# A change to a kernel

A Trainium2 kernel in Tile. Each change is traced through the code before it is run; then its result is given, and at the end why.

## The inputs

The reference program's inputs, by name, type and shape:

~~~text
L0_attn_x: float32 [1, 2048, 256]
L0_attn_W_qkv: float32 [256, 768]
L0_attn_W_o: float32 [256, 256]
L0_ffn_w_gate_up: float32 [2048, 256]
L0_ffn_w_proj: float32 [256, 1024]
L1_attn_Wq: float32 [256, 256]
L1_attn_bq: float32 [256]
L1_attn_Wk: float32 [256, 256]
L1_attn_bk: float32 [256]
L1_attn_Wv: float32 [256, 256]
L1_attn_bv: float32 [256]
L1_attn_Wo: float32 [256, 256]
L1_attn_bo: float32 [256]
L1_ffn_w_gate: float32 [256, 1024]
L1_ffn_w_up: float32 [256, 1024]
L1_ffn_w_down: float32 [1024, 256]
~~~

## The kernel

This version passes the check below. Parts that the changes do not touch are left out, as marked.

~~~python
from collections import deque
from contextlib import ExitStack
import ml_dtypes
import numpy as np
import concourse.bass as bass
import concourse.tile as tile
from concourse import mybir
from concourse._compat import with_exitstack
from concourse.masks import make_identity
F32 = mybir.dt.float32
BF16 = mybir.dt.bfloat16
AF = mybir.ActivationFunctionType
# ... lines 13 to 15 left out
P = 128
S = 2048
E = 256
DC = E // P
H = 16
D = E // H
SLOT = 32
G = 4
F = 1024
FC = F // P
# ... lines 26 to 31 stand in the diff
@with_exitstack
def macaron_kernel(ctx: ExitStack, tc: tile.TileContext, a, out):
    nc = tc.nc
    cpool = ctx.enter_context(tc.tile_pool(name="const", bufs=1))
    wpool = ctx.enter_context(tc.tile_pool(name="weights", bufs=1))
    xpool = ctx.enter_context(tc.tile_pool(name="x", bufs=1))
    ps2 = ctx.enter_context(tc.tile_pool(name="ps2", bufs=2, space=PSUM))
    ps3 = ctx.enter_context(tc.tile_pool(name="ps3", bufs=3, space=PSUM))
    ps1 = ctx.enter_context(tc.tile_pool(name="ps1", bufs=1, space=PSUM))
    def ps_pair(name):
        return ps2.tile([P, 2, CH], F32, tag="pair", name=name)
    def ps_one(name):
        return ps3.tile([P, CH], F32, tag="one", name=name)
    def ps_acc(name):
        return ps1.tile([P, CH], F32, tag="acc", name=name)
# ... lines 47 to 56 left out
    xs = [xpool.tile([P, DC, CH], F32, tag=f"x{c}", name=f"x{c}") for c in range(NCH)]
    xns = [xpool.tile([P, DC, CH], F32, tag=f"xn{c}", name=f"xn{c}") for c in range(NCH)]
# ... lines 59 to 62 left out
    ident = cpool.tile([P, P], F32, name="ident")
# ... lines 64 to 76 left out
    ones_m = cpool.tile([P, P], F32, name="ones_m")
    nc.vector.memset(ones_m, 1.0)
    eps_ln = cpool.tile([P, 1], F32, name="eps_ln")
    nc.vector.memset(eps_ln, 1e-5)
    eps_rms = cpool.tile([P, 1], F32, name="eps_rms")
    nc.vector.memset(eps_rms, 4 * float(np.finfo(np.float32).eps))
    lpool = ctx.enter_context(tc.tile_pool(name="ln", bufs=1))
    ffn0_scope = ExitStack()
    w0pool = ffn0_scope.enter_context(tc.tile_pool(name="weights0", bufs=1, side="right"))
    wgu0 = w0pool.tile([P, DC, 2 * F], F32, name="wgu0")
    wp0 = w0pool.tile([P, FC, E], F32, name="wp0")
    slope4 = w0pool.tile([P, H], F32, name="slope4")
# ... lines 89 to 91 left out
    block_of = w0pool.tile([P, P], BF16, name="block_of")
    later_block = w0pool.tile([P, P], BF16, name="later_block")
    raw_scope = ExitStack()
    rp = raw_scope.enter_context(tc.tile_pool(name="quant_raw", bufs=6))
    qp = raw_scope.enter_context(tc.tile_pool(name="quant", bufs=3))
    def quantize(i):
        if i < 4 * DC:
            n, dc = (0, 2, 1, 3)[i // DC], i % DC
            raw = rp.tile([P, 512], F32, tag="raw", name=f"raw{i}")
            nc.sync.dma_start(
                out=raw, in_=a["w_gu0"][dc * P : (dc + 1) * P, n * 512 : (n + 1) * 512]
            )
            dst = wgu0[:, dc, n * 512 : (n + 1) * 512]
        else:
            n = i - 4 * DC
            raw = rp.tile([P, 2, E], F32, tag="raw", name=f"raw{i}")
            nc.sync.dma_start(
                out=raw,
                in_=a["w_p0"][n * 2 * P : (n + 1) * 2 * P, :].rearrange("(fc p) d -> p fc d", p=P),
            )
            raw = raw.rearrange("p f d -> p (f d)")
            dst = wp0[:, 2 * n : 2 * n + 2, :].rearrange("p f d -> p (f d)")
        wb = qp.tile([P, 512], BF16, tag="wb", name=f"wb{i}")
        nc.vector.tensor_copy(wb, raw)
        aw = qp.tile([P, 512], BF16, tag="aw", name=f"aw{i}")
# ... lines 117 to 122 stand in the diff
        sc = qp.tile([P, 512], BF16, tag="sc", name=f"sc{i}")
        nc.vector.tensor_scalar(sc, ps, 1.0 / 64.0, 1e-8, ALU.mult, ALU.max)
        big = qp.tile([P, 512], BF16, tag="big", name=f"big{i}")
        nc.vector.scalar_tensor_tensor(big, sc, 257.0 / 512.0, aw, ALU.mult, ALU.is_lt)
        q = qp.tile([P, 512], BF16, tag="q", name=f"q{i}")
        nc.vector.tensor_tensor(q, big, sg, ALU.mult)
        wh = qp.tile([P, 512], BF16, tag="wh", name=f"wh{i}")
        nc.vector.tensor_tensor(wh, q, sc, ALU.mult)
# ... lines 131 to 137 stand in the diff
        wqkv = wpool.tile([P, DC, 3 * E], F32, tag="wqkv", name=f"wqkv{layer}")
        nc.sync.dma_start(out=wqkv, in_=a[f"w_qkv{layer}"].rearrange("(dc p) f -> p dc f", p=P))
        wo = wpool.tile([P, G // 2, E], F32, tag="wo", name=f"wo{layer}")
        nc.sync.dma_start(out=wo, in_=a[f"w_o{layer}"].rearrange("(q p) d -> p q d", p=P))
        return wqkv, wo
    background = deque()
# ... lines 144 to 154 stand in the diff
            x, xn = xs[c], xns[c]
            s = lpool.tile([P, CH], F32, tag="s", bufs=2, name=f"s_{name}")
            nc.gpsimd.tensor_tensor(s, x[:, 0, :], x[:, 1, :], ALU.add)
            yield
            pm = ps_one(f"pm_{name}")
            nc.tensor.matmul(pm, lhsT=mean_m, rhs=s, start=True, stop=True)
            xc = lpool.tile([P, DC, CH], F32, tag="xc", name=f"xc_{name}")
            nc.vector.tensor_tensor(
                xc, x, pm.unsqueeze(1).to_broadcast([P, DC, CH]), ALU.subtract
            )
            nc.scalar.activation(xn, xc, AF.Square)
            v = lpool.tile([P, CH], F32, tag="s", bufs=2, name=f"v_{name}")
            nc.gpsimd.tensor_tensor(v, xn[:, 0, :], xn[:, 1, :], ALU.add)
# ... lines 168 to 178 stand in the diff
    def gate_up(xn, wgu, f, name):
        pg = ps_pair(f"pg_{name}")
        for half in range(2):
            for dc in range(DC):
                nc.tensor.matmul(
                    pg[:, half, :],
                    lhsT=wgu[:, dc, half * F + f * P : half * F + (f + 1) * P],
                    rhs=xn[:, dc, :],
                    start=dc == 0,
# ... lines 188 to 196 stand in the diff
                rhs=h[:, f, :],
# ... lines 198 to 204 stand in the diff
        nc.scalar.activation(sl, pg[:, 0, :], AF.Silu)
        nc.vector.tensor_tensor(to, sl, pg[:, 1, :], ALU.mult)
    def steps0(c, h, hp, name):
        ss = hp.tile([P, CH], F32, tag="ss", bufs=2, name=f"ss_{name}")
        for f in range(FC):
            member(xns[c], wgu0, f, h[:, f, :], hp, name)
            if f == 0:
                nc.gpsimd.tensor_tensor(ss, h[:, f, :], h[:, f, :], ALU.mult)
            else:
                sq = hp.tile([P, CH], F32, tag="sq", bufs=2, name=f"sq_{name}_{f}")
                nc.scalar.activation(sq, h[:, f, :], AF.Square)
                nc.gpsimd.tensor_tensor(ss, ss, sq, ALU.add)
            yield
        return ss
# ... lines 219 to 230 stand in the diff
            yield
    def steps1(c, h, hp, name, sparse):
        for q in range(FC // 4):
            hr = hp.tile([P, 4, CH], F32, tag="hr", bufs=2, name=f"hr_{name}_{q}")
            for r in range(4):
                member(xns[c], w1[0], 4 * q + r, hr[:, r, :], hp, name)
                if r == 3:
                    sparse.append(sparsify(h[:, 4 * q : 4 * q + 4, :], hr, hp, f"{name}_{q}"))
                yield
    def sparsify(h, hr, hp, name):
        ab = hp.tile([P, 4, CH], F32, tag="ab", bufs=1, name=f"ab_{name}")
        nc.scalar.activation(ab, hr, AF.Abs)
        ge = hp.tile([P, 6, CH], BF16, tag="ge", bufs=2, name=f"ge_{name}")
        at = 0
        for m in range(3):
# ... lines 246 to 252 left out
            at += n
            if m == 0:
                yield
        ct = hp.tile([P, 4, CH], BF16, tag="ct", bufs=2, name=f"ct_{name}")
        nc.gpsimd.tensor_tensor(ct[:, 0, :], ge[:, 0, :], ge[:, 1, :], ALU.add)
        nc.gpsimd.tensor_tensor(ct[:, 0, :], ct[:, 0, :], ge[:, 2, :], ALU.add)
        nc.gpsimd.tensor_tensor(ct[:, 1, :], ge[:, 0, :], ge[:, 3, :], ALU.subtract)
        nc.gpsimd.tensor_tensor(ct[:, 1, :], ct[:, 1, :], ge[:, 4, :], ALU.subtract)
        yield
        nc.vector.tensor_tensor(ct[:, 2:4, :], ge[:, 1:3, :], ge[:, 3:5, :], ALU.add)
        nc.vector.tensor_tensor(ct[:, 2, :], ct[:, 2, :], ge[:, 5, :], ALU.subtract)
        nc.vector.tensor_tensor(ct[:, 3, :], ct[:, 3, :], ge[:, 5, :], ALU.add)
        bounds = ((2.0, ALU.is_ge), (-1.0, ALU.is_le), (0.0, ALU.is_le), (1.0, ALU.is_le))
# ... lines 266 to 332 stand in the diff
        VW = D + 1
        with ExitStack() as st:
            kv = st.enter_context(tc.tile_pool(name=f"kv{layer}", bufs=1))
            ap = st.enter_context(tc.tile_pool(name=f"at{layer}", bufs=2))
            kT = [
                kv.tile([P, G, CH], F32, tag=f"kT{c}", name=f"kT{layer}_{c}") for c in range(NCH)
            ]
            va = [
# ... lines 341 to 446 stand in the diff
                if n not in mxs:
# ... lines 448 to 464 stand in the diff
                    else:
                        junk = ap.tile(
                            [P, CH], BF16, tag="junk", bufs=1, name=f"jk{layer}_{n}_{t}_{hh}"
                        )
                        nc.vector.tensor_tensor_reduce(
                            out=junk[:, 0:w],
                            in0=pq,
                            in1=mask_w[:, CH - w : CH],
                            scale=1.0,
                            scalar=MASK,
                            op0=ALU.add,
# ... lines 476 to 510 stand in the diff
                kc, t = divmod(kb, T)
                lo = t * P if kc == c else 0
# ... lines 513 to 525 stand in the diff
                kc, t = divmod(kb, T)
                lo = t * P if kc == c else 0
# ... lines 528 to 540 stand in the diff
                    for i in range(2):
                        h = 4 * g + 2 * hp + i
                        nc.scalar.activation(
                            pT[:, i, lo:CH],
                            ps[:, i, lo:CH],
                            AF.Exp,
                            bias=alibi[:, h, off : off + 1],
                            scale=0.25,
                        )
                else:
                    nc.scalar.activation(pT[:, :, lo:CH], ps[:, :, lo:CH], AF.Exp, scale=0.25)
                if kc == c:
# ... lines 553 to 562 left out
            def av_part(n, kb, pTs, part):
                c, g = divmod(n, G)
                kc, t = divmod(kb, T)
                lo = t * P if kc == c else 0
# ... lines 567 to 604 left out
            def output(c, dc):
                po = ps_one(f"pwo{layer}_{c}_{dc}")
                for q in range(G // 2):
                    nc.tensor.matmul(
                        po,
                        lhsT=wo[:, q, dc * P : (dc + 1) * P],
                        rhs=zs[c][:, q, :],
                        start=q == 0,
                        stop=q == G // 2 - 1,
                    )
                if layer == 0:
                    nc.vector.tensor_tensor(xs[c][:, dc, :], po, xs[c][:, dc, :], ALU.add)
                else:
                    nc.vector.scalar_tensor_tensor(
# ... lines 619 to 643 stand in the diff
                later.append((now[0] + steps, fn, args))
            def run_due(all_of=False):
                while True:
                    due = [x for x in later if all_of or x[0] <= now[0]]
                    if not due:
# ... lines 649 to 674 stand in the diff
            last = None
            def turned(n):
                if n % 2 == 1:
                    c, q = divmod(n // 2, G // 2)
                    at(2, turn_back, c, q)
# ... lines 680 to 716 stand in the diff
            av_part(*last, 0)
            av_part(*last, 1)
            turned(last[0])
            run_due(all_of=True)
            background.extend(held)
            held.clear()
    def ending(c, stage):
        if stage == "f3":
            nc.sync.dma_start(
                out=out[:, c * CH : (c + 1) * CH].rearrange("(dc p) s -> p dc s", p=P), in_=xs[c]
# ... lines 727 to 740 stand in the diff
    for t, k in (
        (slope4, "slope4"), (base4, "base4"), (alibi, "alibi"), (jcol, "jcol"),
        (block_of, "block_of"), (later_block, "later_block"),
    ):
# ... lines 745 to 751 stand in the diff
    w1pool = ctx.enter_context(tc.tile_pool(name="weights1", bufs=1))
    wgu1 = w1pool.tile([P, DC, 2 * F], F32, name="wgu1")
    nc.sync.dma_start(out=wgu1, in_=a["w_gu1"].rearrange("(dc p) f -> p dc f", p=P))
    wd1 = w1pool.tile([P, FC, E], F32, name="wd1")
    nc.sync.dma_start(out=wd1, in_=a["w_d1"].rearrange("(fc p) d -> p fc d", p=P))
# ... lines 757 to 770 stand in the diff
    base = (np.arange(NCH) * CH + CH // 2).astype(f32)
    p = np.arange(P)[:, None, None]
    off = np.arange(T * NCH)[None, None, :]
    rel = (p + P * (off - (NCH - 1) * T) - CH // 2).astype(f32)
    theta = np.power(10000.0, -(np.arange(0, D, 2) / D)).astype(f32).repeat(2)
    angles = np.arange(S, dtype=f32)[:, None] * theta[None, :]
    sign = np.tile(np.array([-1.0, 1.0], f32), D // 2)
    b = np.arange(P)[:, None] % SLOT
    block = np.arange(P)[None, :] // SLOT
    block_of = (b == block).astype(ml_dtypes.bfloat16)
    later_block = np.where((b > block) & (b < P // SLOT), f32(MASK), f32(0))
    def by_tile(v):
        return np.ascontiguousarray(v.reshape(S // P, P, D).transpose(1, 0, 2))
    return {
        "block_of": block_of,
        "later_block": later_block.astype(ml_dtypes.bfloat16),
        "slope4": np.tile(4 * slopes, (P, 1)),
        "base4": np.tile((4 * slopes)[None, :] * base[:, None], (P, 1, 1)),
# ... lines 789 to 795 left out
def kernel(**inputs):
# ... lines 797 to 800 left out
    v = {k: np.asarray(x) for k, x in inputs.items()}
    def grouped(w):
        return w.reshape(FC // 4, P, 4, -1).transpose(0, 2, 1, 3).reshape(F, -1)
    arrays = {
        "xT": v["L0_attn_x"][0].T,
        "w_gu0": v["L0_ffn_w_gate_up"].T,
        "w_p0": v["L0_ffn_w_proj"].T,
        "w_qkv0": v["L0_attn_W_qkv"],
        "w_o0": _pairs(v["L0_attn_W_o"]),
        "w_gu1": np.concatenate(
            [grouped(v["L1_ffn_w_gate"].T).T, grouped(v["L1_ffn_w_up"].T).T], axis=1
        ),
        "w_d1": grouped(v["L1_ffn_w_down"]),
# ... lines 814 to 820 stand in the diff
    arrays.update(_constants())
    arrays = {f"in_{k}": np.ascontiguousarray(x) for k, x in arrays.items()}
    nc = _bacc.Bacc("TRN2", target_bir_lowering=False, num_devices=1)
    args = {
        k[3:]: nc.dram_tensor(k, x.shape, _mybir.dt.from_np(x.dtype), kind="ExternalInput").ap()
        for k, x in arrays.items()
    }
    out = nc.dram_tensor("out_dram", (E, S), F32, kind="ExternalOutput").ap()
# ... lines 829 to 831 left out
    return np.ascontiguousarray(r.results[0]["out_dram"].T)[None]
~~~

## The check

Each version is built for the chip and then run in the instruction-level simulator with its race detector on. The run must end, and the outputs must be finite and agree with the reference within bounds. A version can fail by a data race, a semaphore race, a deadlock, NaN or inf, wrong values, a read of memory that it has not written, or a refusal by the build. The simulator fills memory that was never written with NaN and refuses most reads of bytes that still belong to an earlier tile. Tile gives a tile its slot at its first write; tiles of one tag take their slots in the order in which the code first writes them, while other ready work may be reordered; a deadlock over slots is found when the kernel is built. The race detector takes semaphore waits and drains, with what follows from them, as order. Queue order serves between TensorE's matmuls and transposes, except in the row-tile case below; on another engine it does not order a compute instruction's write after an earlier compute instruction's read, whatever the distance. It also counts as data races, when nothing orders them, two engines on one PSUM bank and 32-partition quadrant, reads included; two matmuls from different row tiles of one tiling mode into one bank and quadrant; and two Pool instructions in which different Q7 cores both read or both write the same 16 partitions, the cores being counted from each operand's start partition. A wait on an engine's compute instruction covers its earlier compute instructions. Most reads of SBUF or PSUM bytes last written under another tensor's name are refused, padding included.

## Change 1, to the kernel above

~~~diff
--- before.py
+++ after.py
@@ -26,6 +26,8 @@
 CH = 512
 NCH = S // CH
 T = CH // P
+ORDER = (1, 2, 3, 0)
+HALF = 64
 MASK = -1.0e30
 RB = D
 RM = D + 1
@@ -117,6 +119,7 @@
         nc.scalar.activation(aw, wb, AF.Abs)
         sg = qp.tile([P, 512], BF16, tag="sg", name=f"sg{i}")
         nc.scalar.activation(sg, wb, AF.Sign)
+        yield
         ps = ps_one(f"psq{i}")
         nc.tensor.matmul(ps, lhsT=half_m, rhs=aw, start=True, stop=True)
         yield
@@ -131,7 +134,7 @@
         df = qp.tile([P, 512], BF16, tag="df", name=f"df{i}")
         nc.vector.tensor_tensor(df, wh, wb, ALU.subtract)
         wq = qp.tile([P, 512], BF16, tag="wq", name=f"wq{i}")
-        nc.vector.tensor_tensor(wq, wb, df, ALU.add)
+        nc.gpsimd.tensor_tensor(wq, wb, df, ALU.add)
         nc.scalar.copy(dst, wq)
         yield
     def load_attn(layer):
@@ -144,11 +147,25 @@
     held = deque()
     pending = [0] * NCH
     def pull():
-        if background and next(background[0], "end") == "end":
+        while background and next(background[0], "end") == "end":
             background.popleft()
     def ready(c):
         while pending[c]:
             pull()
+    def root(ps, eps, scale, name):
+        tt = lpool.tile([P, CH // SLOT, SLOT], F32, tag="tt", name=f"tt_{name}")
+        nc.vector.transpose(tt.rearrange("p b s -> p (b s)"), ps)
+        r = lpool.tile([P, CH // SLOT], F32, tag="r", bufs=2, name=f"r_{name}")
+        nc.scalar.activation(r, tt[:, :, 0], AF.Sqrt, bias=eps, scale=scale)
+        return r
+    def spread(r, name):
+        nc.vector.reciprocal(r, r)
+        sd = lpool.tile([P, CH], F32, tag="sd", bufs=2, name=f"sd_{name}")
+        nc.vector.transpose(
+            sd.rearrange("p (b s) -> p b s", s=SLOT),
+            r.unsqueeze(2).to_broadcast([P, CH // SLOT, SLOT]),
+        )
+        return sd
     def layernorm(c, name):
         pending[c] += 1
         def pieces():
@@ -168,11 +185,11 @@
             yield
             pv = ps_one(f"pv_{name}")
             nc.tensor.matmul(pv, lhsT=mean_m, rhs=v, start=True, stop=True)
-            sd = lpool.tile([P, CH], F32, tag="s", bufs=2, name=f"sd_{name}")
-            nc.scalar.activation(sd, pv, AF.Sqrt, bias=eps_ln)
-            nc.vector.reciprocal(sd, sd)
+            r = root(pv, eps_ln, 1.0, f"ln_{name}")
             yield
-            nc.vector.tensor_tensor(xn, xc, sd.unsqueeze(1).to_broadcast([P, DC, CH]), ALU.mult)
+            sd = spread(r, f"ln_{name}")
+            for dc in range(DC):
+                nc.gpsimd.tensor_tensor(xn[:, dc, :], xc[:, dc, :], sd, ALU.mult)
             pending[c] -= 1
             yield
         return pieces()
@@ -188,9 +205,8 @@
                     stop=dc == DC - 1,
                 )
         return pg
-    def down(h, w, dc, name):
-        po = ps_one(f"po_{name}_{dc}")
-        for f in range(FC):
+    def down(po, h, w, dc, fs):
+        for f in fs:
             nc.tensor.matmul(
                 po,
                 lhsT=w[:, f, dc * P : (dc + 1) * P],
@@ -198,7 +214,6 @@
                 start=f == 0,
                 stop=f == FC - 1,
             )
-        return po
     def member(xn, wgu, f, to, hp, name):
         pg = gate_up(xn, wgu, f, f"{name}_{f}")
         sl = hp.tile([P, CH], F32, tag="sl", bufs=2, name=f"sl_{name}_{f}")
@@ -219,12 +234,13 @@
     def tail0(c, h, ss, hp, name):
         pss = ps_one(f"pss_{name}")
         nc.tensor.matmul(pss, lhsT=ones_m, rhs=ss, start=True, stop=True)
-        inv = hp.tile([P, CH], F32, tag="inv", name=f"inv_{name}")
-        nc.scalar.activation(inv, pss, AF.Sqrt, bias=eps_rms, scale=4.0 / F)
-        nc.vector.reciprocal(inv, inv)
+        r = root(pss, eps_rms, 4.0 / F, f"rms_{name}")
+        yield
+        inv = spread(r, f"rms_{name}")
         yield
         for dc in range(DC):
-            po = down(h, wp0, dc, name)
+            po = ps_one(f"po_{name}_{dc}")
+            down(po, h, wp0, dc, range(FC))
             y = hp.tile([P, CH], F32, tag="y", bufs=2, name=f"y_{name}_{dc}")
             nc.vector.tensor_tensor(y, po, inv, ALU.mult)
             nc.gpsimd.tensor_tensor(xs[c][:, dc, :], y, xs[c][:, dc, :], ALU.add)
@@ -266,67 +282,60 @@
         for r in (2, 3, 0, 1):
             bound, op = bounds[r]
             nc.vector.scalar_tensor_tensor(h[:, r, :], ct[:, r, :], bound, hr[:, r, :], op, ALU.mult)
-            if r == 3:
+            if r == 2:
                 yield
         yield
-    def tail1(c, h, name):
-        yield
-        for dc in range(DC):
-            po = down(h, w1[1], dc, name)
-            nc.vector.scalar_tensor_tensor(
-                xs[c][:, dc, :], po, 0.5, xs[c][:, dc, :], ALU.mult, ALU.add
-            )
-            yield
+    def tail1(c, h, name, at_end):
+        pos = [ps_acc(f"po_{name}_0"), ps_one(f"po_{name}_1")]
+        for fs in (range(FC // 2), range(FC // 2, FC)) if at_end else (range(FC),):
+            for dc in range(DC):
+                down(pos[dc], h, w1[1], dc, fs)
+                if fs[-1] == FC - 1:
+                    nc.vector.scalar_tensor_tensor(
+                        xs[c][:, dc, :], pos[dc], 0.5, xs[c][:, dc, :], ALU.mult, ALU.add
+                    )
+                yield
     def feed_forwards(stages):
         with tc.tile_pool(name=f"ffn_{stages[0][1]}", bufs=1) as hp:
             tail = None
-            for s, (kind, stage) in enumerate(stages):
-                when = (0, 1, 3) if kind == 0 else (0, 2, 4)
-                for c in range(NCH):
+            sparse = deque()
+            for s, (kind, stage, order) in enumerate(stages):
+                for c in order:
                     ready(c)
                     name = f"{stage}_{c}"
                     h = hp.tile([P, FC, CH], F32, tag="h", bufs=2, name=f"h_{name}")
-                    sparse = deque()
                     if kind == 0:
                         work = steps0(c, h, hp, name)
                     else:
                         work = steps1(c, h, hp, name, sparse)
                     for f in range(FC):
                         next(work)
-                        if tail:
-                            if f in tail[0]:
-                                next(tail[1])
+                        if sparse and next(sparse[0], "end") == "end":
+                            sparse.popleft()
+                        if tail and f in tail[0]:
+                            next(tail[1])
                             if f == tail[0][-1]:
                                 tail[2]()
                                 tail = None
-                        for k in range(2):
-                            if sparse and next(sparse[0], "end") == "end":
-                                sparse.popleft()
-                        if quants:
-                            for k in range(2):
-                                next(quants[0])
-                            quants.popleft()
+                        quantize_on()
                         pull()
-                        if len(background) > 1 and not sparse:
-                            pull()
-                    if kind == 0:
-                        try:
-                            next(work)
-                        except StopIteration as end:
-                            rest = tail0(c, h, end.value, hp, name)
-                    else:
-                        rest = tail1(c, h, name)
-                    for p in sparse:
-                        for _ in p:
-                            pass
                     def done(c=c, s=s):
                         if s == len(stages) - 1:
                             ending(c, stages[s][1])
                         else:
                             background.append(layernorm(c, f"{stages[s + 1][1]}_{c}"))
-                    tail = (when, rest, done)
-            for _ in tail[1]:
-                pass
+                    if kind == 0:
+                        try:
+                            next(work)
+                        except StopIteration as end:
+                            tail = ((0, 1, 2, 4), tail0(c, h, end.value, hp, name), done)
+                    else:
+                        last = s == len(stages) - 1 and c == order[-1]
+                        tail = ((4, 5), tail1(c, h, name, last), done)
+            for k, _ in enumerate(tail[1]):
+                while k == 1 and sparse:
+                    if next(sparse[0], "end") == "end":
+                        sparse.popleft()
             tail[2]()
     def attention(layer, following):
         wqkv, wo = attn_w[layer]
@@ -341,106 +350,119 @@
                 kv.tile([P, T, H * VW + SLOT - VW], F32, tag=f"va{c}", name=f"va{layer}_{c}")
                 for c in range(NCH)
             ]
-            qtok = [
-                kv.tile([P, T, H, SLOT], F32, tag=f"qt{i}", name=f"qt{layer}_{i}") for i in range(2)
+            qtok = [kv.tile([P, H, SLOT], F32, tag=f"qt{i}", name=f"qt{layer}_{i}") for i in range(2)]
+            ktok = [kv.tile([P, H, SLOT], F32, tag=f"kt{i}", name=f"kt{layer}_{i}") for i in range(2)]
+            more_q = [
+                kv.tile([P, T, 4, SLOT], F32, tag=f"mq{i}", name=f"mq{layer}_{i}") for i in range(2)
             ]
-            ktok = [kv.tile([P, H, SLOT], F32, tag=f"kt{i}", name=f"kt{layer}_{i}") for i in range(2)]
+            for i in range(2):
+                nc.gpsimd.memset(ktok[i], 0.0)
+                nc.gpsimd.memset(ktok[i][:, :, RM : RM + 1], 1.0)
+            nc.gpsimd.memset(va[0], 1.0)
             for i in range(2):
                 nc.gpsimd.memset(qtok[i], 0.0)
-                nc.gpsimd.memset(ktok[i], 0.0)
-                nc.gpsimd.memset(ktok[i][:, :, RM : RM + 1], 1.0)
-            for c in range(NCH):
-                nc.gpsimd.memset(va[c], 1.0)
+                if layer == 0:
+                    nc.gpsimd.tensor_copy(qtok[i][:, :, RB], slope4)
+            nc.gpsimd.memset(va[1], 1.0)
+            for i in range(2):
+                nc.gpsimd.memset(more_q[i], 0.0)
+            nc.gpsimd.memset(va[2], 1.0)
+            nc.gpsimd.memset(va[3], 1.0)
             acc = ps_acc(f"pav{layer}")
             qTs = {}
             qMs = {}
             zts = {}
             zs = {}
-            def prep(c):
-                xn = xns[c]
-                qt = qtok[c % 2]
-                qT = ap.tile([P, G, CH], F32, tag="qT", bufs=2, name=f"qT{layer}_{c}")
-                qTs[c] = qT
-                nc.gpsimd.memset(qt[:, :, :, RM : RM + 1], 0.0)
-                if layer == 0:
-                    for t in range(T):
-                        nc.gpsimd.tensor_copy(qt[:, t, :, RB], slope4)
+            def project(c, t, lo, hi):
+                pp = ps_one(f"pp{layer}_{c}_{t}_{lo}")[:, 0 : hi - lo]
+                for dc in range(DC):
+                    nc.tensor.matmul(
+                        pp,
+                        lhsT=xns[c][:, dc, t * P : (t + 1) * P],
+                        rhs=wqkv[:, dc, lo:hi],
+                        start=dc == 0,
+                        stop=dc == DC - 1,
+                    )
+                return pp
+            def rotate(pp, lo, tt, to, name):
+                raw = ap.tile([P, H, D], F32, tag="rr", bufs=2, name=f"rr{name}")
+                nc.vector.tensor_tensor(
+                    raw,
+                    pp.rearrange("p (h d) -> p h d", d=D),
+                    b_qkv[:, lo : lo + E].rearrange("p (h d) -> p h d", d=D),
+                    ALU.add,
+                )
+                turned = ap.tile([P, H, D], F32, tag="rs", bufs=1, name=f"rs{name}")
+                for o in range(2):
+                    nc.gpsimd.tensor_tensor(
+                        turned[:, :, o::2],
+                        raw[:, :, 1 - o :: 2],
+                        sin_t[:, tt, o::2].unsqueeze(1).to_broadcast([P, H, D // 2]),
+                        ALU.mult,
+                    )
+                nc.vector.tensor_tensor(
+                    raw, raw, cos_t[:, tt, :].unsqueeze(1).to_broadcast([P, H, D]), ALU.mult
+                )
+                nc.gpsimd.tensor_tensor(to, raw, turned, ALU.add)
+            def turn(tok, to, name):
+                pt = ps_one(f"pt{name}").rearrange("p (g s) -> p g s", g=G)
+                for g in range(G):
+                    nc.tensor.transpose(
+                        pt[:, g, :],
+                        tok[:, 4 * g : 4 * g + 4, :].rearrange("p h s -> p (h s)"),
+                        ident,
+                    )
+                nc.scalar.copy(to, pt)
+            def prep_kv(c):
+                ready(c)
                 for t in range(T):
                     tt = c * T + t
                     kt = ktok[tt % 2]
-                    def project(lo, hi):
-                        pp = ps_one(f"pp{layer}_{tt}_{lo}")[:, 0 : hi - lo]
-                        for dc in range(DC):
-                            nc.tensor.matmul(
-                                pp,
-                                lhsT=xn[:, dc, t * P : (t + 1) * P],
-                                rhs=wqkv[:, dc, lo:hi],
-                                start=dc == 0,
-                                stop=layer == 0 and dc == DC - 1,
-                            )
-                        if layer == 1:
-                            nc.tensor.matmul(
-                                pp,
-                                lhsT=ones_m[0:1, :],
-                                rhs=b_qkv[:, lo:hi],
-                                start=False,
-                                stop=True,
-                            )
-                        return pp
-                    qk = project(0, 2 * E).rearrange("p (h d) -> p h d", d=D)
+                    pp = project(c, t, E, 3 * E)
+                    vs = va[c][:, t, 0 : H * VW].rearrange("p (h d) -> p h d", d=VW)[:, :, 0:D]
+                    pv = pp[:, E : 2 * E].rearrange("p (h d) -> p h d", d=D)
                     if layer == 0:
                         nc.gpsimd.tensor_copy(
                             kt[:, :, RB], jcol[:, tt : tt + 1].to_broadcast([P, H])
                         )
-                        nc.scalar.copy(qt[:, t, :, 0:D], qk[:, 0:H, :])
-                        nc.scalar.copy(kt[:, :, 0:D], qk[:, H : 2 * H, :])
+                        nc.scalar.copy(
+                            kt[:, :, 0:D], pp[:, 0:E].rearrange("p (h d) -> p h d", d=D)
+                        )
+                        nc.scalar.copy(vs, pv)
                     else:
-                        direct = ap.tile([P, 2 * H, D], F32, tag="rc", bufs=1, name=f"rc{tt}")
+                        rotate(pp[:, 0:E], E, tt, kt[:, :, 0:D], f"k{tt}")
                         nc.vector.tensor_tensor(
-                            direct,
-                            qk,
-                            cos_t[:, tt, :].unsqueeze(1).to_broadcast([P, 2 * H, D]),
-                            ALU.mult,
-                        )
-                        turned = ap.tile([P, 2 * H, D], F32, tag="rs", bufs=1, name=f"rs{tt}")
-                        for o in range(2):
-                            nc.vector.tensor_tensor(
-                                turned[:, :, o::2],
-                                qk[:, :, 1 - o :: 2],
-                                sin_t[:, tt, o::2].unsqueeze(1).to_broadcast([P, 2 * H, D // 2]),
-                                ALU.mult,
-                            )
-                        nc.gpsimd.tensor_tensor(
-                            kt[:, :, 0:D], direct[:, H:, :], turned[:, H:, :], ALU.add
-                        )
-                        nc.gpsimd.tensor_tensor(
-                            qt[:, t, :, 0:D], direct[:, 0:H, :], turned[:, 0:H, :], ALU.add
+                            vs,
+                            pv,
+                            b_qkv[:, 2 * E :].rearrange("p (h d) -> p h d", d=D),
+                            ALU.add,
                         )
                     yield
-                    pv = project(2 * E, 3 * E)
-                    nc.scalar.copy(
-                        va[c][:, t, 0 : H * VW].rearrange("p (h d) -> p h d", d=VW)[:, :, 0:D],
-                        pv.rearrange("p (h d) -> p h d", d=D),
-                    )
+                    if t > 0:
+                        turn(ktok[(tt - 1) % 2], kT[c][:, :, (t - 1) * P : t * P], f"k{layer}_{tt - 1}")
+                        yield
+                turn(kt, kT[c][:, :, (T - 1) * P :], f"k{layer}_{tt}")
+                done.add(("kv", c))
+                yield
+            def prep_q(c):
+                ready(c)
+                qT = ap.tile([P, G, CH], F32, tag="qT", bufs=2, name=f"qT{layer}_{c}")
+                qTs[c] = qT
+                for t in range(T):
+                    tt = c * T + t
+                    qt = qtok[tt % 2]
+                    pp = project(c, t, 0, E)
+                    if layer == 0:
+                        nc.scalar.copy(qt[:, :, 0:D], pp.rearrange("p (h d) -> p h d", d=D))
+                    else:
+                        rotate(pp, 0, tt, qt[:, :, 0:D], f"q{tt}")
                     yield
-                    pt = ps_one(f"ptk{layer}_{tt}").rearrange("p (g s) -> p g s", g=G)
-                    for g in range(G):
-                        nc.tensor.transpose(
-                            pt[:, g, :],
-                            kt[:, 4 * g : 4 * g + 4, :].rearrange("p h s -> p (h s)"),
-                            ident,
-                        )
-                    nc.scalar.copy(kT[c][:, :, t * P : (t + 1) * P], pt)
-                    yield
-                    pt = ps_one(f"ptq{layer}_{tt}").rearrange("p (g s) -> p g s", g=G)
-                    for g in range(G):
-                        nc.tensor.transpose(
-                            pt[:, g, :],
-                            qt[:, t, 4 * g : 4 * g + 4, :].rearrange("p h s -> p (h s)"),
-                            ident,
-                        )
-                    nc.scalar.copy(qT[:, :, t * P : (t + 1) * P], pt)
-                    yield
+                    if t > 0:
+                        turn(qtok[(tt - 1) % 2], qT[:, :, (t - 1) * P : t * P], f"q{layer}_{tt - 1}")
+                        yield
+                turn(qt, qT[:, :, (T - 1) * P :], f"q{layer}_{tt}")
+                done.add(("q", c))
+                yield
             mxs = {}
             def mx_unit(n, t, kc, slots):
                 c, g = divmod(n, G)
@@ -448,17 +470,17 @@
                     mxs[n] = ap.tile([P, T, 4, NCH], F32, tag="mx", name=f"mx{layer}_{n}")
                 mx = mxs[n]
                 w = (t + 1) * P if kc == c else CH
-                pqs = []
                 for hh in slots:
                     r0 = hh * SLOT
                     pq = ps_one(f"pq{layer}_{n}_{t}_{kc}_{hh}")[:, 0:w]
-                    nc.tensor.matmul(
-                        pq,
-                        lhsT=qTs[c][r0 : r0 + SLOT, g, t * P : (t + 1) * P],
-                        rhs=kT[kc][r0 : r0 + SLOT, g, 0:w],
-                        start=True,
-                        stop=True,
-                    )
+                    for m in range(0, P, HALF):
+                        nc.tensor.matmul(
+                            pq[m : m + HALF, :],
+                            lhsT=qTs[c][r0 : r0 + SLOT, g, t * P + m : t * P + m + HALF],
+                            rhs=kT[kc][r0 : r0 + SLOT, g, 0:w],
+                            start=True,
+                            stop=True,
+                        )
                     to = mx[:, t, hh, kc : kc + 1]
                     if kc < c:
                         nc.vector.tensor_reduce(to, pq, AX.X, ALU.max)
@@ -476,35 +498,41 @@
                             op1=ALU.max,
                             accum_out=to,
                         )
-            def mx_end(n):
+            def mx_end(n, k):
                 c, g = divmod(n, G)
                 hs = slice(4 * g, 4 * g + 4)
-                qt = qtok[c % 2]
+                mq = more_q[k % 2]
                 neg = ap.tile([P, T, 4], F32, tag="neg", name=f"neg{layer}_{n}")
                 nc.vector.tensor_reduce(
                     neg, mxs.pop(n)[:, :, :, 0 : c + 1], AX.X, ALU.max, negate=True
                 )
                 if layer == 0:
                     nc.gpsimd.tensor_tensor(
-                        qt[:, :, hs, RM],
+                        mq[:, :, :, RM],
                         neg,
                         base4[:, c, hs].unsqueeze(1).to_broadcast([P, T, 4]),
                         ALU.add,
                     )
-                    nc.gpsimd.memset(qt[:, :, hs, RB : RB + 1], 0.0)
+                    nc.gpsimd.tensor_scalar(
+                        mq[:, :, :, RB],
+                        slope4[:, hs].unsqueeze(1).to_broadcast([P, T, 4]),
+                        -1.0,
+                        None,
+                        ALU.mult,
+                    )
                 else:
-                    nc.gpsimd.tensor_copy(qt[:, :, hs, RM], neg)
-            def mx_turn(n):
+                    nc.gpsimd.tensor_copy(mq[:, :, :, RM], neg)
+            def mx_turn(n, k):
                 c, g = divmod(n, G)
                 pt = ps_one(f"ptm{layer}_{n}")
                 for t in range(T):
                     nc.tensor.transpose(
                         pt[:, t * P : (t + 1) * P],
-                        qtok[c % 2][:, t, 4 * g : 4 * g + 4, :].rearrange("p h s -> p (h s)"),
+                        more_q[k % 2][:, t, :, :].rearrange("p h s -> p (h s)"),
                         ident,
                     )
-                qM = ap.tile([P, CH], F32, tag="qM", bufs=3, name=f"qM{layer}_{n}")
-                nc.scalar.copy(qM, pt)
+                qM = ap.tile([P, CH], F32, tag="qM", bufs=2, name=f"qM{layer}_{n}")
+                nc.vector.tensor_tensor(qM, pt, qTs[c][:, g, :], ALU.add)
                 qMs[n] = qM
             def st_pair(n, kb, hp):
                 c, g = divmod(n, G)
@@ -513,13 +541,14 @@
                 ps = ps_pair(f"pst{layer}_{n}_{kb}_{hp}")
                 for i in range(2):
                     r0 = (2 * hp + i) * SLOT
-                    nc.tensor.matmul(
-                        ps[:, i, lo:CH],
-                        lhsT=kT[kc][r0 : r0 + SLOT, g, t * P : (t + 1) * P],
-                        rhs=qMs[n][r0 : r0 + SLOT, lo:CH],
-                        start=True,
-                        stop=not (layer == 0 and kc == c),
-                    )
+                    for m in range(0, P, HALF):
+                        nc.tensor.matmul(
+                            ps[m : m + HALF, i, lo:CH],
+                            lhsT=kT[kc][r0 : r0 + SLOT, g, t * P + m : t * P + m + HALF],
+                            rhs=qMs[n][r0 : r0 + SLOT, lo:CH],
+                            start=True,
+                            stop=not (layer == 0 and kc == c),
+                        )
                 return ps
             def exp_pair(n, kb, hp, ps):
                 c, g = divmod(n, G)
@@ -528,13 +557,14 @@
                 if layer == 0 and kc == c:
                     for i in range(2):
                         r0 = (2 * hp + i) * SLOT
-                        nc.tensor.matmul(
-                            ps[:, i, lo : lo + P],
-                            lhsT=block_of[r0 : r0 + SLOT, :],
-                            rhs=later_block[r0 : r0 + SLOT, :],
-                            start=False,
-                            stop=True,
-                        )
+                        for m in range(0, P, HALF):
+                            nc.tensor.matmul(
+                                ps[m : m + HALF, i, lo : lo + P],
+                                lhsT=block_of[r0 : r0 + SLOT, m : m + HALF],
+                                rhs=later_block[r0 : r0 + SLOT, :],
+                                start=False,
+                                stop=True,
+                            )
                 pT = ap.tile([P, 2, CH], F32, tag="pT", bufs=5, name=f"pT{layer}_{n}_{kb}_{hp}")
                 if layer == 0:
                     off = kb - c * T + (NCH - 1) * T
@@ -619,25 +649,34 @@
                         xs[c][:, dc, :], po, b_o[:, dc : dc + 1], xs[c][:, dc, :], ALU.add, ALU.add
                     )
                 if dc == DC - 1:
-                    (held if c else background).append(layernorm(c, f"{following}_{c}"))
-            NG = NCH * G
+                    (background if c == ORDER[0] else held).append(
+                        layernorm(c, f"{following}_{c}")
+                    )
+            groups = [c * G + g for c in ORDER for g in range(G)]
+            slots = []
+            first = []
+            for n in groups:
+                first.append(len(slots))
+                slots += [(n, kb) for kb in range((n // G + 1) * T)]
             LEAD = 3
-            mx_list = []
-            mx_cum = []
-            for n in range(NG):
-                c = n // G
-                mx_list += [(n, t, kc) for t in range(T) for kc in range(c + 1)]
-                mx_cum.append(len(mx_list))
-            at_list = []
-            at_cum = []
-            for n in range(NG):
-                at_cum.append(len(at_list))
-                at_list += [(n, kb) for kb in range((n // G + 1) * T)]
-            knots = [max(a - LEAD, -1) + 1e-6 * n for n, a in enumerate(at_cum)]
-            def target(i):
-                if i >= knots[-1]:
-                    return mx_cum[-1]
-                return int(np.interp(i, knots, mx_cum))
+            maxima = {}
+            def put(slot, k, t, kc):
+                maxima.setdefault(max(slot, -1), []).append((groups[k], k, t, kc))
+            c0 = ORDER[0]
+            for kc in range(c0):
+                for t in range(T):
+                    put(-1, 0, t, kc)
+            for t in range(T):
+                put(-1, 0, t, c0)
+            for k in range(1, len(groups)):
+                c = groups[k] // G
+                at0, width = first[k - 1] - LEAD, first[k] - first[k - 1]
+                for j, t in enumerate((2, 1, 0)):
+                    put(at0 + j, k, t, c)
+                full = [(t, kc) for kc in range(c) for t in range(T)]
+                for j, (t, kc) in enumerate(full):
+                    put(at0 + LEAD + j * (width - T) // len(full), k, t, kc)
+                put(at0 + width - 1, k, 3, c)
             later = []
             now = [0]
             def at(steps, fn, *args):
@@ -649,26 +688,36 @@
                         return
                     later.remove(due[0])
                     due[0][1](*due[0][2])
-            prepared = {}
-            def drain(c):
-                while c in prepared:
-                    if next(prepared[c], "end") == "end":
-                        del prepared[c]
-            pos = [0]
-            def mx_next(slots):
-                n, t, kc = mx_list[pos[0]]
-                drain(n // G)
-                mx_unit(n, t, kc, slots)
-                if 3 in slots:
-                    pos[0] += 1
-                    if pos[0] == mx_cum[n]:
-                        mx_end(n)
-                        at(1, mx_turn, n)
-            ready(0)
-            prepared[0] = prep(0)
-            drain(0)
-            while pos[0] < target(-1):
-                mx_next((0, 1, 2, 3))
+            done = set()
+            preps = deque()
+            def step():
+                while preps and next(preps[0], "end") == "end":
+                    preps.popleft()
+            def need(*what):
+                while what not in done:
+                    assert preps, what
+                    step()
+            left = {}
+            for units in maxima.values():
+                for u in units:
+                    left[u[0]] = left.get(u[0], 0) + 1
+            def mx_next(unit, heads):
+                n, k, t, kc = unit
+                need("q", n // G)
+                need("kv", kc)
+                mx_unit(n, t, kc, heads)
+                if 3 in heads:
+                    left[n] -= 1
+                    if not left[n]:
+                        mx_end(n, k)
+                        at(1, mx_turn, n, k)
+            preps.extend((prep_kv(0), prep_q(c0)))
+            need("q", c0)
+            preps.extend(prep_kv(c) for c in range(1, c0 + 1))
+            for unit in maxima[-1]:
+                step()
+                step()
+                mx_next(unit, (0, 1, 2, 3))
                 pull()
                 now[0] += 1
                 run_due()
@@ -680,37 +729,38 @@
                     if q == G // 2 - 1:
                         for dc in range(DC):
                             at(3 + dc, output, c, dc)
-            for i, (n, kb) in enumerate(at_list):
-                c, g = divmod(n, G)
-                if g == 0 and kb == 0 and c + 1 < NCH:
-                    ready(c + 1)
-                    prepared[c + 1] = prep(c + 1)
+            for i, (n, kb) in enumerate(slots):
+                c = n // G
+                if kb == 0 and n % G == 0:
+                    j = ORDER.index(c) + 1
+                    if j < NCH:
+                        if ORDER[j] > c:
+                            preps.append(prep_kv(ORDER[j]))
+                        preps.append(prep_q(ORDER[j]))
                 if n not in qMs:
                     run_due(all_of=True)
-                more = target(i) - pos[0]
-                rate = -(-16 // (3 * (c + 1) * T))
+                units = maxima.get(i, [])
                 pTs = [None, None]
                 ps = st_pair(n, kb, 1)
-                if more > 0:
-                    mx_next((0, 1))
+                if units:
+                    mx_next(units[0], (0, 1))
                 pTs[1] = exp_pair(n, kb, 1, ps)
                 if last:
                     av_part(*last, 0)
                 ps = st_pair(n, kb, 0)
-                if more > 0:
-                    mx_next((2, 3))
+                if units:
+                    mx_next(units[0], (2, 3))
                 pTs[0] = exp_pair(n, kb, 0, ps)
                 if last:
                     av_part(*last, 1)
                     if last[0] != n:
                         turned(last[0])
-                for _ in range(more - 1):
-                    mx_next((0, 1, 2, 3))
+                for unit in units[1:]:
+                    mx_next(unit, (0, 1, 2, 3))
                 run_due()
-                for _ in range(rate):
-                    if c + 1 in prepared and next(prepared[c + 1], "end") == "end":
-                        del prepared[c + 1]
-                if c + 1 not in prepared:
+                if preps and (c == c0 or i % 2):
+                    step()
+                else:
                     pull()
                 last = (n, kb, pTs)
                 now[0] += 1
@@ -727,14 +777,26 @@
             )
         else:
             background.append(layernorm(c, f"after_{stage}_{c}"))
+    def quantizer():
+        tiles = [quantize(i) for i in range(6 * DC)]
+        next(tiles[0])
+        next(tiles[1])
+        next(tiles[0])
+        for i, q in enumerate(tiles):
+            next(q)
+            if i + 1 < len(tiles):
+                next(tiles[i + 1])
+            if i + 2 < len(tiles):
+                next(tiles[i + 2])
+            yield
+    quants = quantizer()
+    def quantize_on():
+        next(quants, None)
     load_x(0, nc.scalar)
-    first = layernorm(0, "f0_0")
-    quants = deque(quantize(i) for i in range(6 * DC))
+    begin = layernorm(0, "f0_0")
     for k in range(4):
-        q = quants.popleft()
-        next(q)
-        next(first)
-        next(q)
+        next(begin)
+        next(quants)
     for c in range(1, NCH):
         load_x(c, nc.scalar)
         background.append(layernorm(c, f"f0_{c}"))
@@ -745,7 +807,7 @@
         nc.gpsimd.dma_start(out=t, in_=a[k])
     attn_w = {0: load_attn(0)}
     w1 = None
-    feed_forwards([(0, "f0")])
+    feed_forwards([(0, "f0", range(NCH))])
     raw_scope.close()
     attention(0, "f1")
     attn_w[1] = load_attn(1)
@@ -757,14 +819,14 @@
     w1 = (wgu1, wd1)
     cos_t = w1pool.tile([P, S // P, D], F32, name="cos_t")
     sin_t = w1pool.tile([P, S // P, D], F32, name="sin_t")
-    b_qkv = w1pool.tile([1, 3 * E], F32, name="b_qkv")
+    b_qkv = w1pool.tile([P, 3 * E], F32, name="b_qkv")
     b_o = w1pool.tile([P, DC], F32, name="b_o")
     for t, k in ((cos_t, "cos"), (sin_t, "sin"), (b_qkv, "b_qkv1"), (b_o, "b_o1")):
         nc.sync.dma_start(out=t, in_=a[k])
-    feed_forwards([(0, "f1"), (1, "f2")])
+    feed_forwards([(0, "f1", ORDER), (1, "f2", (ORDER[0], ORDER[-1], *ORDER[1:-1]))])
     ffn0_scope.close()
     attention(1, "f3")
-    feed_forwards([(1, "f3")])
+    feed_forwards([(1, "f3", ORDER)])
 def _constants():
     f32 = np.float32
     slopes = (2.0 ** (-8.0 / np.arange(1, H + 1))).astype(f32)
@@ -814,7 +876,9 @@
         "w_qkv1": np.concatenate(
             [v["L1_attn_Wq"].T, v["L1_attn_Wk"].T, v["L1_attn_Wv"].T], axis=1
         ),
-        "b_qkv1": np.concatenate([v["L1_attn_bq"], v["L1_attn_bk"], v["L1_attn_bv"]])[None, :],
+        "b_qkv1": np.tile(
+            np.concatenate([v["L1_attn_bq"], v["L1_attn_bk"], v["L1_attn_bv"]]), (P, 1)
+        ),
         "w_o1": _pairs(v["L1_attn_Wo"].T),
         "b_o1": v["L1_attn_bo"].reshape(DC, P).T,
     }
~~~

### Trace

**Step 1. The hunks, in order.**
- Constants: `ORDER = (1, 2, 3, 0)`, `HALF = 64`.
- `quantize`: one more yield before the `psq` matmul; `wq` moves to Pool.
- `pull` becomes a `while`; new `root` and `spread` use lpool tags `tt` (1), `r` (2) and `sd` (2).
- `layernorm` uses them; its product moves to Pool, per `dc`.
- `down` takes `po` and a range `fs`.
- `tail0` gains a yield; `inv` is now an `sd` tile.
- `sparsify`: the yield in the last loop moves from `r == 3` to `r == 2`.
- `tail1` uses `ps_acc` and `ps_one`, split in halves when `at_end`.
- `feed_forwards`: one `sparse` queue for all chunks, one advance per `f`, tails at (0, 1, 2, 4) or (4, 5).
- `attention`: token-sized `qtok`, new `more_q`, split `prep_kv` and `prep_q`, 64-column matmuls, `qM` as a sum with 2 bufs, new slot lists `maxima`.
- Quantizer driver, per-partition `b_qkv`, stage orders.

**Step 2. Quantizer.** `quantize` yields three times: after `sg`, after the matmul, and at the end. Before the loop, tile 0 gets two nexts and tile 1 one. Trip i=0: tile 0 finishes, tile 1 does its matmul, tile 2 its first piece. Trip 11 touches only tile 11. Four calls before the feed forward finish tiles 0..3, which are n=0 and n=2, as `gate_up` needs for f=0..3. Tiles 4..7 follow at f=0..3, before f=4 needs them. `wp0` is complete at f=7 of chunk 0, and `tail0` reads it in chunk 1. Live `wb` tiles number at most 3, equal to `bufs=3`.

**Step 3. `root` and `spread`.** Every row of `pv` holds the same values, because `mean_m` sums over all partitions. After the 32×32 transpose, `tt[32a+i, b, 0]` = var[32b+i]. `spread` transposes r broadcast along 32, giving `sd[p, 32b+j]` = r[j, b], the value of token 32b+j. For `ones_m` the same holds. Could `sd` run out of slots? `inv` lives from f=1 to f=4 and a layernorm spreads every fourth pull, so at most one falls in between; two slots suffice.

**Step 4. 64-column matmuls.** `pq[m : m + HALF, :]` covers quadrants 0-1, then 2-3. The Trainium skill's PSUM page says a starting matmul clears only the bank on the quadrants it writes, so the second half does not clear the first. In `st_pair`, i=0 and i=1 are different banks, and the mask matmul repeats the same `r0`, bank and quadrants. No two row tiles meet in one bank before it is evacuated.

**Step 5. Bias rows.** `qtok` holds `slope4` in RB (layer 0) and 0 in RM. `more_q` gets `neg + base4` in RM and `-slope4` in RB, its other columns zeroed by memset. The sum `qM = pt + qT` gives RB = 0 and RM = the shift, as before. For layer 1, RB is 0 on both sides. `rotate` adds the bias first and multiplies `raw` by the cosine after Pool's reads; Tile tracks that write after read.

**Step 6. Slot lists.** k=1: `at0 = -3`, so t=2,1,0 go to slot -1; the full units go to slots 0..3 and t=3 to slot 4. `mx_turn` falls at slot 5, before slot 8. For c=0, `full` is empty, so no division occurs; the last unit is at `first[k]-4`. `kv(1)` has 8 yields and four prologue units give 8 steps, so it is complete before kc=1. `qM` with 2 slots: at width 4, `qM(k+2)` is written at `first[k+1]+1`, after the last use of `qM(k)`.

**Step 7. Space.** `qtok` shrinks by 12 KiB per partition in all, `more_q` adds 4 KiB, and `qM` loses 2 KiB. PSUM stays at 4 + 3 + 1 banks. Nothing here suggests a refusal.

**Step 8. How many nexts does `sparsify` need?** The yields are: at `m == 0`; after the Pool `ct` lines; at `if r == 2`; and after the loop. So piece 1 ends at m=0, piece 2 ends after `ct[:, 1, :]`, piece 3 writes h row r=2, and piece 4 writes rows 3, 0 and 1. A fifth next returns "end". The loop advances it by
`if sparse and next(sparse[0], "end") == "end": sparse.popleft()`,
once per f. The fifth next thus uses up an f without starting the following generator, unlike `pull`, which has a `while`. Each chunk makes two generators, 10 nexts, while it has 8 values of f. Does the queue still meet the tail at f=4?

**Step 9. By hand, stage f2, chunks A=1, B=0, C=2.**
- A: f=3 appends q0A and runs piece 1; f=4,5,6 run pieces 2,3,4; f=7 appends q1A, and the next returns "end" for q0A.
- B: f=0..3 run q1A pieces 1..4; q0B is appended at f=3. f=4: end of q1A, then the tail of A reads a complete h. f=5,6,7 run q0B pieces 1,2,3; q1B is appended at f=7.
- C: f=0 runs q0B piece 4; f=1 is its end; f=2,3 run q1B pieces 1 and 2. f=4 runs q1B piece 3, writing only row 6 of h_B.

Then, in the same trip, `if tail and f in tail[0]: next(tail[1])` starts `tail1` for B. `at_end` is false, so `fs = range(FC)` and `down(pos[0], h, w1[1], 0, range(8))` reads `rhs=h[:, f, :]` for f=0..7. Rows 4, 5 and 7 of h_B are written only by piece 4, at f=5.

**Step 10. Does anything else write those rows?** `steps1` gives `member` the target `hr[:, r, :]`, not h. Only `sparsify` writes h. The drain `while k == 1 and sparse` stands after all chunks and serves only the last tail. The removed `for p in sparse: for _ in p: pass` used to finish each chunk before its tail. Tile orders by traced code order, so the matmul precedes the write and piece 4 merely becomes a write after that read. h has `bufs=2` and the f1 stage used the same tag in the same pool, so the slot holds an older tile's bytes.

**Step 11. Could slots lock up first?** `hr` has 2 slots. At C f=4 the third `hr` tile waits for q1B piece 4, which comes later in the code. That piece needs `ct`, its own `hr` and the early tail matmul, none of which needs the new `hr`; Tile may issue it first. No cycle is seen, though this is the nearest rival. In chunk D the tail of C is worse: at f=4 q1C has run only piece 1, so rows 4..7 of h_C are all unwritten.

**Step 12. Weighing.** The early f0 stage and attention 0 show no fault. The certain fault on any schedule is the read of h rows 4, 5 and 7 of f2's second chunk before `sparsify` writes them. The forecast is a refused read of bytes of an earlier tile; a slot deadlock is possible but less likely.

Verdict before the run: it reads memory that it has not written, or goes out of bounds (chance of passing: 4 in 100).

### Result

The version deadlocked.

~~~text
DeadlockException: Deadlock detected!
Tile hr_f2_2_0_10077 (needed by I-10085, InstTensorTensor from kernel.py::221) is waiting for a slot of tag 'hr' of pool 'ffn_f1' (bufs=2); all of that tag's slots are held by hr_f2_0_0_9942, hr_f2_0_1_9993.
Tile pg_f2_2_2_10102 (needed by I-10103, InstMatmult from kernel.py::200) is waiting for a slot of tag 'pair' of pool 'ps2' (bufs=2); all of that tag's slots are held by pg_f2_2_0_10078, pg_f2_2_1_10094.
If the tiles on a line above must be live at the same time, raise bufs= for their tag or give some of them another tag.
  line 893, in kernel: with _tile.TileContext(nc) as tc:
~~~

## Trying a fix

Step 8's fifth next is the fault; Step 9 puts piece 4 of q0B at C's f=0. Line one's hr_f2_2_0 is first written there, just before that piece frees hr_f2_0_0. Step 11 wrongly saw no cycle. Line two's pg_f2_2_2 likely follows. Change `if` to `while`, just as `pull` has it.

~~~diff
--- before.py
+++ after.py
@@ -311,5 +311,5 @@
                     for f in range(FC):
                         next(work)
-                        if sparse and next(sparse[0], "end") == "end":
+                        while sparse and next(sparse[0], "end") == "end":
                             sparse.popleft()
                         if tail and f in tail[0]:
~~~

Each generator now costs four trips: q0 runs its pieces at f=3 to 6, q1 at f=7 and the next chunk's f=0 to 2. Two `hr` slots then free before the next writes, and h is complete before the tail at f=4. The last chunk's first half of `tail1` needs only q0, which is finished. The remaining risk is a race or slot fault in attention that the build error hid; the counts there come out. Chance of passing: 85 in 100.

The patched version passed the check.

The pass confirms the lag as the cause: one `while` ends both waits, and no second fault showed. It does not prove what kept piece 4 from going ahead, and the patched version was not run on a chip. The patch cures the fault. It keeps the shared queue and the overlap with the tail, and adds a piece only on trips where a generator ends. The drain under `while k == 1 and sparse:` needs no mending, since it already repeats.

## Why change 1 failed

The message shows the slot rule at work: a tile's first write needs a free slot of its tag, and a slot is freed only after the last use of the tile that holds it. The message does not name what keeps the fourth piece from going ahead; likely it queues behind the waiting write on Vector.

Before the change these lines were protected twice. Each trip gave `sparse` up to two calls through `for k in range(2)`, and `for p in sparse:` finished every generator before the next chunk began.

On a chip. The build stops while the instructions are being ordered, so no program exists and nothing reaches a chip.

The trace in hindsight. Steps 8 and 9 counted the cadence correctly: five calls against four trips. Step 11 then missed the first collision and named a later one: "At C f=4 the third `hr` tile waits for q1B piece 4". The tile first written at that trip is the second of chunk C; the first of chunk C is already written at f=0, where step 9 had put q0B piece 4. There `next(work)` stands above the `sparse` line, so the wait precedes its release in code.

Step 11 dismissed the cycle with "Tile may issue it first", assuming that reordering would occur. Writing each tile's first write beside its predecessor's last read would have shown the inversion four trips before the tail.

The read of rows 4, 5 and 7 of the second chunk's `h`, ranked first in step 12, follows from the code, but the build stopped before it could be run. In the patched version the fourth piece of q1B falls at f=2 of chunk C, before the tail at f=4, so that fault is absent too. Step 12 was wrong to call that read certain on any schedule and the slot deadlock less likely: the build found no schedule.

To carry over. When a generator that frees a tile is advanced once per trip, count its `next` calls including the one that returns "end", and compare each tile's last use with the first write of the tile that needs its slot. Do not close an inversion there on the hope that the scheduler reorders.
